# A change to a kernel

A Trainium2 kernel in raw Bass. Each change is traced through the code before it is run; then its result is given, and at the end why.

## The inputs

From the reference program:

~~~python
kernel_name = 'mk_gnn_ffn_d1_gnn_r32_635c2d'
~~~

The reference program's inputs, by name, type and shape:

~~~text
x: float32 [10000, 512]
src: int32 [5000]
dst: int32 [5000]
edge_type_2: int32 [5000]
L0_gnn_basis1: float32 [30, 512, 512]
L0_gnn_att1: float32 [2, 30]
L0_gnn_gate_w1: float32 [2, 512, 1]
L0_gnn_root1: float32 [512, 512]
L0_gnn_bias1: float32 [512]
L0_gnn_basis2: float32 [30, 512, 512]
L0_gnn_att2: float32 [2, 30]
L0_gnn_gate_w2: float32 [2, 512, 1]
L0_gnn_root2: float32 [512, 512]
L0_gnn_bias2: float32 [512]
L0_ffn_gate_w: float32 [8, 512]
L0_ffn_gate_b: float32 [8]
L0_ffn_sw1: float32 [2, 64, 512]
L0_ffn_sb1: float32 [2, 64]
L0_ffn_sw2: float32 [2, 512, 64]
L0_ffn_sb2: float32 [2, 512]
L0_ffn_rw1: float32 [8, 64, 512]
L0_ffn_rb1: float32 [8, 64]
L0_ffn_rw2: float32 [8, 512, 64]
L0_ffn_rb2: float32 [8, 512]
~~~

## The kernel

This version passes the check below. Parts that the changes do not touch are left out, as marked.

~~~python
import itertools
from contextlib import ExitStack
import concourse.bass as bass
from concourse import mybir
F32 = mybir.dt.float32
F32R = mybir.dt.float32r
I32 = mybir.dt.int32
I16 = mybir.dt.int16
BF16 = mybir.dt.bfloat16
ALU = mybir.AluOpType
ACT = mybir.ActivationFunctionType
AX_X = mybir.AxisListType.X
P = 128
# ... lines 14 to 31 left out
def gnn_moe_kernel(nc, x, src, dst, etype, basis, att, gate_w, root, bias,
                   moe_gate_wT, moe_gate_b, w1T, sb1, rb1, w2T, sb2, rb2, out):
    N, H = x.shape
    E = src.shape[0]
    KC = H // P
    QT = 4
    NB = basis[0].shape[0]
    R = att[0].shape[0]
# ... lines 40 to 47 left out
    NPAIR = (E + R * (PW - 1)) // PW
    ET = 2 * NPAIR
# ... lines 50 to 65 left out
    A0, B0, L0, C0 = 0, NA, NA + ET, NT + ET
    D0, E0 = C0 + NC, C0 + NC + ET
# ... lines 68 to 84 left out
    records = nc.dram_tensor("records", (P * ET + P * EC, 2), I32, kind="Internal").ap()
    src_rows = nc.dram_tensor("src_rows", (ET, P), I16, kind="Internal").ap()
# ... lines 87 to 89 left out
    with ctx:
        base = nc.sbuf_base + (-nc.sbuf_base) % 64
        top = [base]
        def place(name, shape, dt=F32, at=None):
            size = 2 if dt in (I16, BF16) else 4
            for n in shape[1:]:
                size *= n
            if at is None:
                at = top[0]
                top[0] = at + size + (-size) % 32
            return nc.alloc_sbuf_tensor_at(name, shape, dt, offset=at), at + size + (-size) % 32
        def sb(name, shape, dt=F32):
            return place(name, shape, dt)[0]
        ident = sb("ident", [P, P])
        ones_lower = sb("ones_lower", [P, PW])
        ones, lower = ones_lower[:, 0:P], ones_lower[:, P:PW]
        before = sb("before", [P, P])
        gatew0_at = top[0]
        gatew = [sb(f"gatew{l}", [P, R, H]) for l in range(2)]
        bias_b = [sb(f"bias_b{l}", [P, H]) for l in range(2)]
        att_c = sb("att_c", [BP, 2, R])
        sub_mask = sb("sub_mask", [BP, ISUB])
        att_block = [sb(f"att_block{l}", [BP, 2, 32]) for l in range(2)]
        rel = sb("rel", [P, NPAIR + 1], I32)
        dst_slot = sb("dst_slot", [P, ET], I32)
        src_slot = sb("src_slot", [P, ET])
        src_row16 = sb("src_row16", [ET, P], I16)
        scat_slot = sb("scat_slot", [P, ET], I32)
        dups = sb("dups", [P, ET])
        trash_f = sb("trash_f", [P, ET])
        keep = sb("keep", [P, ET])
        bn = sb("bn", [P, 4, 2, 6])
        mv = sb("mv", [P, 4, 2, 2])
        rstd = sb("rstd", [P, 4, 2])
        nmr = sb("nmr", [P, 4, 2])
        ebn = sb("ebn", [P, 4, 6])
        emv = sb("emv", [P, 4, 2])
        erstd = sb("erstd", [P, 4, 1])
        enmr = sb("enmr", [P, 4, 1])
        logit = sb("logit", [P, 4])
        gate = sb("gate", [P, 4])
        e_type = sb("e_type", [ER, EC], I32)
        e_src = sb("e_src", [ER, EC], I32)
        e_dst = sb("e_dst", [ER, EC], I32)
        e_rec = sb("e_rec", [P, EC, 2], I32)
        e_zero = sb("e_zero", [ER, EC])
        e_scan = sb("e_scan", [ER, EC])
        e_f = sb("e_f", [ER, 4, EC])
        e_i = sb("e_i", [ER, 4, EC], I32)
        e_pos = sb("e_pos", [P, EC], I32)
        e_iota = sb("e_iota", [ER, EC])
# ... lines 141 to 146 stand in the diff
        gw = sb("gw", [P, KC, NE])
        gbias = sb("gbias", [P, 1])
        b1 = sb("b1", [P, 1])
        NR2 = NE + 2
        b2 = sb("b2", [P, H])
        b2lo = sb("b2lo", [P, H])
        b2r = sb("b2r", [P, H], F32R)
        lo_row = sb("lo_row", [P, 1])
        kinds = sb("kinds", [P, 6, NKIND])
        lim_base = sb("lim_base", [P, 2, NKIND])
        row_index = sb("row_index", [P, 2])
        token_base = sb("token_base", [P, QT])
        token_last = sb("token_last", [P, QLAST])
        valid = sb("valid", [P, QLAST])
        again_row = sb("again_row", [P, QLAST])
        hidden_part = sb("hidden_part", [P, 1])
        far_row = sb("far_row", [P, 2])
        out_row = sb("out_row", [P, 4, 2], I32)
        common = top[0]
        w1sh, e1 = place("w1sh", [P, KC, P], F32R, at=common)
        w1qh, e2 = place("w1qh", [P, KC, len(CHAIN), P], F32R, at=e1)
        w2l, e3 = place("w2l", [P, FC, H], F32R, at=e2)
        w2h, e4 = place("w2h", [P, FC, H], F32R, at=e3)
        w1sl, e5 = place("w1sl", [P, KC, P], F32R, at=e4)
        stage_w2, _ = place("stage_w2", [P, FC, H], at=e2)
        stage_w1s, _ = place("stage_w1s", [P, KC, P], at=e4)
        root1h, a1 = place("root1h", [P, KC, H], F32R, at=common)
        root1l, a2 = place("root1l", [P, KC, H], F32R, at=a1)
        basis_t, a3 = place("basis_t", [BP, 2, 4, H], at=a2)
        wevac, a4 = place("wevac", [P, 2, H], at=a3)
        th_b, a5 = place("th_b", [P, 2, H], F32R, at=a3)
        tl_b, a6 = place("tl_b", [P, 2, H], F32R, at=a5)
        assert e3 <= a3 <= e4
        late = max(e5, a4, a6)
        top[0] = late
        root2h, root2l = sb("root2h", [P, KC, H], F32R), sb("root2l", [P, KC, H], F32R)
        root2_end = top[0]
        w1ql, q1 = place("w1ql", [P, KC, len(CHAIN), P], F32R, at=root2_end)
        stage_w1q, _ = place("stage_w1q", [P, KC, len(CHAIN), P], at=root2_end)
        wrh, wrl = sb("wrh", [P, R * ISUB, H], F32R), sb("wrl", [P, R * ISUB, H], F32R)
        m_at = top[0]
        row_src = sb("row_src", [P, ET * P], I16)
        stage0, s1 = place("stage0", [P, KC, H], at=m_at)
        assert s1 <= top[0]
        late_out, _ = place("late_out", [P, 2, H], at=m_at)
        late_last, _ = place("late_last", [P, 2, H], at=m_at - 8 * H)
        xy_at = top[0]
        xin = sb("xin", [P, 4, 2, H])
        yout_at = top[0]
        yout = sb("yout", [P, 2, 2, H])
# ... lines 197 to 207 left out
        stage1, s2 = place("stage1", [P, KC, H], at=xe_at)
# ... lines 209 to 213 left out
        after = top[0]
# ... lines 215 to 217 left out
        is_kind = sb("is_kind", [P, 3 + QT, NKIND], BF16)
        pos = sb("pos", [P, 4, QT], I32)
        lim = sb("lim", [P, 2, 2, NKIND])
        pick = sb("pick", [P, NF, 6])
        pick_int = sb("pick_int", [1, NF, 4], I32)
        pick_key = sb("pick_key", [P, NKIND])
        pick_top = sb("pick_top", [P, 1])
        pick_all = sb("pick_all", [P, 6, NKIND])
        assert top[0] <= gatew0_at + 4 * R * H
        b1r = place("b1r", [P, len(CHAIN), P], F32R, at=gatew0_at + 4 * R * H)[0]
        top[0] = after
        stage0q, z1 = place("stage0q", [P, QT, XW], at=q1)
        stage1q, g1 = place("stage1q", [P, QT, XW], at=xe_at)
        stage2q, g1 = place("stage2q", [P, QT, XW], at=g1)
        stage3q, g1 = place("stage3q", [P, QT, XW], at=g1)
        tfull, g2 = place("tfull", [P, KC, QT * P], at=g1)
        lgt, g3 = place("lgt", [P, QT * P], at=g2)
        tth, t1 = place("tth", [P, 2, KC, FW], F32R, at=late)
        ttl, t2 = place("ttl", [P, 2, KC, FW], F32R, at=t1)
        xt0, x1 = place("xt0", [P, 2, XW], at=m_at + 2 * 4 * H)
        gelr, x2 = place("gelr", [P, 2, FW], at=x1)
        xt1, x3 = place("xt1", [P, 2, XW], at=xy_at)
        xt2, x4 = place("xt2", [P, 2, XW], at=x3)
        xt3, x5 = place("xt3", [P, 2, XW], at=x4)
        stage4q, x6 = place("stage4q", [P, QT, XW], at=x3)
        assert x6 == x5
        stage = (stage1q, stage2q, stage0q, stage3q, stage4q)
        xt = (xt0, xt1, xt2, xt3)
        gels, x6 = place("gels", [P, FW], at=x5)
        gsh, h1 = place("gsh", [P, FW], F32R, at=xn_at + 8 * H)
        gsl, h2 = place("gsl", [P, FW], F32R, at=h1)
        grh, h3 = place("grh", [P, 2, FW], F32R, at=h2)
        grl, h4 = place("grl", [P, 2, FW], F32R, at=h3)
        cwt, h5 = place("cwt", [P, 2, FW], F32R, at=h4)
        assert z1 <= m_at - 8 * H and t2 <= root2_end and x2 <= xy_at and x6 <= yout_at and h5 <= xe_at
        top[0] = g3
        gwp = sb("gwp", [P, KC, 32])
        qbn = sb("qbn", [P, 2, QT, 6])
        qmv = sb("qmv", [P, 2, QT, 2])
        qrstd = sb("qrstd", [P, 2, QT])
        qnmr = sb("qnmr", [P, 2, QT])
        qvar = sb("qvar", [P, 2, QT])
        lg = sb("lg", [P, 2, QT, NE])
        lg2 = sb("lg2", [P, 2, QT, NE])
        ex = sb("ex", [P, 2, QT, NE])
        sm = sb("sm", [P, QT])
        rc = sb("rc", [P, QT])
        kept = sb("kept", [P, QT, NE])
        mx8 = sb("mx8", [P, QT, 8])
        topv = sb("topv", [P, QT, 8])
        held = sb("held", [P, QT, 4])
        half = sb("half", [P, QT, 2])
        rank = sb("rank", [P, QT, NKIND])
        posf = sb("posf", [P, QT])
        assert top[0] <= scratch_at, (top[0], scratch_at)
        bank = [ctx.enter_context(nc.psum_tensor(f"bank{i}", [P, 512], F32)) for i in range(8)]
        tpb, outb, wb, cnt = bank[0:2], bank[2:4], bank[4:6], bank[6]
        downb, turnb = wb, [*tpb, cnt]
        def sem(name):
            return ctx.enter_context(nc.semaphore(name))
        s_edges = sem("edges_loaded")
        s_bias = sem("first_bias_loaded")
        s_small = sem("first_gates_loaded")
        s_gates2 = sem("second_gates_and_bias_loaded")
        s_root = [sem("root1_loaded"), sem("root2_loaded")]
        s_pool = sem("pool_consts")
        s_const = sem("consts_made")
        s_apart = [sem("vector_waited"), sem("gpsimd_waited")]
        s_zero_rows = sem("trash_rows_zeroed")
        s_chain = sem("vector_chain")
        s_rooth = sem("root_hi")
        s_rootl = sem("root_lo")
        s_cnt = sem("relation_counted")
        s_pos = sem("positions_known")
        s_fill = sem("records_filled")
        s_rec = sem("record_scattered")
        s_recl = sem("records_loaded")
        s_slots = sem("slots_unpacked")
        s_turned = sem("src_slots_turned")
        s_row16 = sem("src_rows_evacuated")
        s_srow = sem("src_rows_stored")
        s_srcb = sem("src_rows_broadcast")
        s_same = sem("same_known")
        s_sidx = sem("scatter_rows_known")
        s_xin = [sem(f"tile_pair_loaded{i}") for i in range(4)]
        s_stat = sem("stats_known")
        s_norm = sem("tile_normalised")
        s_tp = sem("transposed")
        s_hi = sem("hi_written")
        s_lo = sem("lo_written")
        s_mm = sem("product_done")
        s_y = sem("y_written")
        s_msg = sem("message_written")
        s_ystore = [sem(f"y_stored{i}") for i in range(2)]
        s_late = sem("late_rows_added")
        s_late2 = [sem(f"late_rows_added{i}") for i in range(6)]
        s_gx = [sem(f"gathered{i}") for i in range(6)]
        s_est = sem("edge_stats_known")
        s_xn = sem("edge_rows_normalised")
        s_gate = sem("gate_logit")
        s_sig = sem("gate_value")
        s_eh = sem("gated_hi")
        s_el = sem("gated_lo")
        s_scat = [sem(f"scattered{j}") for j in range(2)]
        s_bin = [sem(f"basis_loaded{i}") for i in range(2)]
        s_w = sem("w_rows_formed")
# ... lines 324 to 467 left out
        LAST_E = len(late2_steps) - 1
# ... lines 469 to 474 left out
        def stage_free(eng, q):
            if q == LEAD_GROUPS - 1:
                eng.wait_ge(s_tp, 2 * (NT + ET))
# ... lines 478 to 523 left out
        def wait_turn_bank(eng, part, n):
            if (part, n) not in PLACE:
                wait(eng, s_qtf, KC * n + part - 1)
                return
            place_ = PLACE[part, n]
            if place_ < 3:
                eng.wait_ge(s_lo, 2 * (NT + ET))
# ... lines 531 to 540 left out
            else:
                eng.wait_ge(s_qtf, KC * n + part + 1)
# ... lines 543 to 549 left out
        def _(sp):
# ... lines 551 to 653 left out
                    sp.dma_start(b2lo[96 + i * NR2 + NE:97 + i * NR2 + NE, :],
                                 rb1.rearrange("(a e) f -> a (e f)", a=1)).then_inc(s_sm2, 16)
                for i in range(3):
                    first = 3 * 32 + i * NR2
                    sp.dma_start(b2[first:first + NE, :], rb2).then_inc(s_sm2, 16)
                    if i < 2:
                        sp.dma_start(b2[first + NE:first + NR2, :], sb2).then_inc(s_sm2, 16)
            def load_down_experts():
                sp.wait_ge(s_mm, D0)
                sp.dma_start(stage_w2[:], w2T.rearrange("(c p) d -> p c d", p=P)).then_inc(s_stw, 16)
            def load_up_experts():
                rows = w1T.rearrange("(k p) f -> p k f", p=P)
                sp.dma_start(stage_w1s[:], rows[:, :, 0:P]).then_inc(s_stu, 16)
                sp.dma_start(stage_w1q[:, :, 0:4, :].rearrange("p k c f -> p k (c f)"), rows[:, :, P:FH]).then_inc(s_stu, 16)
            load_pair(SA, Pos(0))
            sp.dma_start(stage0[:], root[0].rearrange("(k p) o -> p k o", p=P)).then_inc(s_root[0], 16)
            for t, a in ((e_type, etype), (e_src, src), (e_dst, dst)):
                sp.dma_start(t[:], a.rearrange("(p c) -> p c", p=ER)).then_inc(s_edges, 16)
            load_pair(SA, Pos(1))
            load_bias(0, s_bias)
            for c in range(2):
                load_basis(0, Pos(c))
                load_pair(SA, Pos(2 + c))
            sp.wait_ge(s_const, 1)
            sp.dma_start(records[0:P * ET, :].rearrange("(p t) c -> p t c", p=P), fill_rec[:]).then_inc(s_fill, 16)
            walk(sp, SA, step)
            flush_stores(SA)
            for c in range(2):
                load_basis(1, Pos(c))
            zero_late_rows(1)
            for k in range(NKIND):
                for j in range(2):
                    first = HEAD + k * KIND + j * P
                    sp.dma_start(sorted_rows[first:first + P, :], zeros[:]).then_inc(s_pads, 16)
            walk(sp, SC, step)
            flush_stores(SC)
            load_down_experts()
            def load_group(q):
                stage_free(sp, q)
                sp.dma_start(stage_of(q)[:, 0:tiles_of(q), 0:H], q_rows(x, q)).then_inc(s_zin[q % 4], 16)
            def load_tile(i):
                q = group_of_pick(i)
                sp.wait_ge(s_pick, i + 1)
                for k in range(4):
                    wait(sp, s_sorted[k], 16 * sum(tiles_of(n) for n in range(k, q + 1, 4)))
                if i < 4:
                    sp.wait_ge(s_tp, 2 * (NT + ET))
                else:
                    sp.wait_ge(s_ost[i % 4], 32 * (i // 4))
# ... lines 703 to 715 stand in the diff
                if g < NG:
                    load_group(3)
            load_group(4)
            load_group(5)
            sp.wait_ge(s_pads, 16 * 2 * NKIND)
            load_tile(0)
            load_group(6)
            load_tile(1)
            load_group(7)
            sp.wait_ge(s_sorted[0], 16 * QT * 2)
            load_tile(2)
            for i in range(NF):
                if exists(i + 3):
                    load_tile(i + 3)
                if group_at(i, 15) is not None and group_at(i, 15) > 7:
                    load_group(group_at(i, 15))
            for i in range(4):
                sp.wait_ge(s_ost[i], 32 * len(range(i, NF, 4)))
        @block.gpsimd
        def _(pool):
            pool.memset(ident[:], 0.0).then_inc(s_pool, 1)
            pool.memset(ones[:], 1.0).then_inc(s_pool, 1)
            for l in range(2):
                for r in range(R):
                    pool.dma_start(att_c[:, l, r:r + 1],
                                   att[l][r].rearrange("(b a) -> b a", a=1).to_broadcast([NB, ISUB])
                                   .rearrange("b (s a) -> b s a", a=1)).then_inc(s_recl, 16)
            pool.memset(zeros[:], 0.0).then_inc(s_pool, 1)
            pool.memset(fill_rec[:], 0).then_inc(s_pool, 1)
            pool.iota(e_iota[:], [[1, EC]], base=0, channel_multiplier=EC,
                      allow_small_or_imprecise_dtypes=True).then_inc(s_pool, 1)
            pool.iota(t_iota[:], [[1, NPAIR + 1]], base=0, channel_multiplier=0,
                      allow_small_or_imprecise_dtypes=True).then_inc(s_pool, 1)
            pool.iota(trash_f[:].rearrange("p (u j) -> p u j", j=2), [[0, NPAIR], [P, 2]], base=TRASH, channel_multiplier=1,
                      allow_small_or_imprecise_dtypes=True).then_inc(s_pool, 1)
            pool.memset(lo_row[:], 1.0).then_inc(s_pool, 1)
            pool.memset(minus_half[:], -0.5)
            pool.memset(b2lo[:], 0.0).then_inc(s_pool, 1)
            pool.memset(b2[:], 0.0).then_inc(s_pool, 1)
            pool.memset(gbias[:], 0.0).then_inc(s_pool, 1)
            pool.wait_ge(s_pool, 11)
            pool.affine_select(out=ident[:], in_=ident[:], compare_op=ALU.not_equal, fill=1.0, base=0,
                               pattern=[[-1, P]], channel_multiplier=1).then_inc(s_pool, 1)
            pool.affine_select(out=lower[:], in_=ones[:], compare_op=ALU.is_gt, fill=0.0, base=0,
                               pattern=[[-1, P]], channel_multiplier=1).then_inc(s_pool, 1)
            pool.affine_select(out=before[:], in_=ones[:], compare_op=ALU.is_gt, fill=0.0, base=0,
                               pattern=[[1, P]], channel_multiplier=-1).then_inc(s_pool, 1)
            pool.iota(fill_rec[:, :, 0].rearrange("p (u j) -> p u j", j=2), [[0, NPAIR], [P, 2]], base=TRASH,
                      channel_multiplier=1).then_inc(s_pool, 1)
# ... lines 765 to 772 left out
            pool.iota(e_pos[:], [[1, EC]], base=P * ET, channel_multiplier=EC).then_inc(s_pool, 1)
# ... lines 774 to 797 left out
            def rstd_of(r, m, mean, var, key, index, done):
# ... lines 799 to 801 left out
                pool.tensor_tensor(r, r, minus_half[:, 0:n], ALU.pow).then_inc(key, 1)
# ... lines 803 to 825 left out
            pool.dma_start(rec[:], records[0:P * ET, :].rearrange("(p t) c -> p t c", p=P)).then_inc(s_recl, 16)
# ... lines 827 to 839 left out
            pool.dma_start(row_src[:],
                           src_rows.rearrange("(a t) p -> a (t p)", a=1).to_broadcast([P, ET * P])).then_inc(s_srcb, 16)
            kind_tables()
            def gather(pr):
                for e, t in ((pr.e, 2 * pr.u), (pr.e + 1, 2 * pr.u + 1)):
                    wait(pool, s_xn, e - 5)
# ... lines 846 to 863 left out
            def edge_root(pr):
                r = erstd[:, pr.two:pr.two + 2, 0]
                pool.wait_ge(s_ers, pr.U + 1)
                pool.tensor_tensor(r, r, minus_half[:, 0:2], ALU.pow).then_inc(s_erp, 1)
# ... lines 868 to 910 left out
            def group_rstd(q):
# ... lines 912 to 917 left out
                pool.tensor_tensor(r, v, minus_half[:, 0:n], ALU.pow).then_inc(s_qrs, 1)
# ... lines 919 to 1011 left out
        def _(act):
# ... lines 1013 to 1034 left out
            def edge_xn(pr):
                for e in (pr.e, pr.e + 1):
                    s = e % 4
                    wait(act, s_el, e - 3)
                    if pr.phase == SB:
                        wait(act, s_est, pr.U + 1)
                        act.activation(xn_e[:, s, :], gx[:, e % 6, :], ACT.Identity, bias=enmr[:, s, :],
                                       scale=erstd[:, s, :]).then_inc(s_xn, 1)
                    else:
# ... lines 1044 to 1046 left out
                        act.activation(xn_e[:, s, :], gx[:, e % 6, :], ACT.Relu).then_inc(s_xn, 1)
# ... lines 1048 to 1144 left out
                    rows = stage_of(q)[:, j, 0:H]
                    act.activation(rows, rows, ACT.Identity, bias=qnmr[:, s, j:j + 1],
                                   scale=qrstd[:, s, j:j + 1]).then_inc(s_qn, 1)
            def q_full(q, k):
                n = tiles_of(q) * P
                act.wait_ge(s_qtp, KC * q + k + 1)
                if k == 0:
                    wait(act, s_lg, q)
                act.activation(tfull[:, k, 0:n], turn_bank(k, q)[:, 0:n], ACT.Copy).then_inc(s_qtf, 1)
            def q_logits(q):
                n = tiles_of(q) * P
                act.wait_ge(s_lg, q + 1)
                wait(act, s_lgx, q)
                act.activation(lgt[:, 0:n], logit_bank(q)[:, 0:n], ACT.Identity, bias=gbias[:, 0:1]).then_inc(s_lgt, 1)
            def q_exp(q):
                n = tiles_of(q)
                act.wait_ge(s_l2, q + 1)
                act.activation(ex[:, :, 0:n, :], lg2[:, :, 0:n, :], ACT.Exp).then_inc(s_ex, 1)
            def f_hi(i, part):
                h = 0 if part == "a" else 1
                act.wait_ge(s_turn, 3 * i + h + 1)
                wait(act, s_ups, i - 1)
                act.activation(tth[:, i % 2, 2 * h:2 * h + 2, :].rearrange("p k t -> p (k t)"), turn_bank(part, i)[:],
                               ACT.Copy).then_inc(s_fhi, 1)
            def f_shares(i):
                act.wait_ge(s_turn, 3 * i + 3)
                wait(act, s_dn, 2 * (i - 1))
                act.activation(cwt[:, i % 2, :], turn_bank("x", i)[:, 0:FW], ACT.Copy).then_inc(s_cwt, 1)
            def gelu_routed(i):
                act.wait_ge(s_upr, i + 1)
                wait(act, s_gturn, i)
                act.activation(gelr[:].rearrange("p j f -> p (j f)"), outb[0][:], ACT.Gelu).then_inc(s_ger, 1)
            def gelu_shared(i):
                act.wait_ge(s_ups, i + 1)
                wait(act, s_gl, i)
                act.activation(gels[:], shared_bank, ACT.Gelu, bias=b1[:, 0:1]).then_inc(s_ges, 1)
            def shared_hi(i):
                act.wait_ge(s_ges, i + 1)
                wait(act, s_dn, 2 * i)
                act.activation(gsh[:], gels[:], ACT.Copy).then_inc(s_gh, 1)
            def routed_hi(i):
                act.wait_ge(s_gturn, i + 1)
                wait(act, s_dn, 2 * i)
                act.activation(grh[:].rearrange("p c t -> p (c t)"), turn_bank("g", i)[:], ACT.Copy).then_inc(s_grh, 1)
            for i in range(len(late2_steps)):
                if i + 1 < len(late2_steps):
                    hi(late2_steps[i + 1])
                if i == 0:
                    message(Pair(SD, NPAIR - 1), 1)
                if i < FC:
# ... lines 1195 to 1200 stand in the diff
            q_norm(1)
            q_logits(0)
            for k in range(KC):
                q_full(1, k)
            q_norm(2, range(2))
            q_exp(0)
            q_norm(2, range(2, QT))
            q_logits(1)
            for k in range(KC):
                q_full(2, k)
            q_exp(1)
            q_logits(2)
            q_norm(3, range(2))
            q_exp(2)
            q_norm(3, range(2, QT))
            for k in range(KC):
                q_full(3, k)
            q_logits(3)
            for n in range(FC + E_SPLITS, SPLITS):
# ... lines 1220 to 1230 stand in the diff
            for i in range(NF):
                q_turn, q_route = turned_in_slot(i), routed_in_slot(i)
                gelu_routed(i)
                if q_turn is not None:
                    q_full(q_turn, 0)
                    q_full(q_turn, 1)
                if q_route is not None:
                    q_logits(q_route)
                gelu_shared(i)
                shared_hi(i)
                routed_hi(i)
                if exists(i + 1):
                    f_hi(i + 1, "a")
                    f_hi(i + 1, "b")
                if q_turn is not None:
                    q_full(q_turn, 2)
                    q_full(q_turn, 3)
                if exists(i + 1):
                    f_shares(i + 1)
                if q_route is not None:
                    q_exp(q_route)
                q = group_at(i, 11)
                if q is not None and q > 5:
                    q_norm(q)
        @block.tensor
        def _(pe):
            def product(out_ap, hi_t, lo_t, hi_m, lo_m, ks, start=True, stop=True):
                ks = list(ks)
                for k in ks:
                    for a, b in ((hi_t, hi_m), (lo_t, hi_m), (hi_t, lo_m)):
                        first = start and k == ks[0] and a is hi_t and b is hi_m
                        last = stop and k == ks[-1] and b is lo_m
                        ins = pe.matmul(out_ap, a(k), b(k), start=first, stop=last)
                return ins
            pe.wait_ge(s_const, 1)
            pe.wait_ge(s_cnt, 1)
            pe.matmul(cnt[0:ER, 0:1], before[0:ER, 0:ER], e_scan[:, EC - 1:EC], start=True, stop=True)
            pe.matmul(cnt[:, 1:2], ones[0:ER, :], e_scan[:, EC - 1:EC], start=True, stop=True).then_inc(s_cnt, 1)
            def transpose(st):
                s = st.T.mod(2)
                wait(pe, s_lo, st.T.times(1, -1))
                if st.layer == 0:
                    wait(pe, s_norm, st.n.times(1, 1))
                    source = xn_a[:, st.t.mod(2), :]
                else:
                    if st.t.mod(2) == 0:
                        wait(pe, s_xin[st.gg.mod(4)], st.gg.div(4).times(16, 16))
                    source = xin[:, st.gg.mod(4), st.t.mod(2), :]
                for k in range(KC):
                    ins = pe.transpose(tpb[s][:, k * P:(k + 1) * P], source[:, k * P:(k + 1) * P], ident[:])
                ins.then_inc(s_tp, 1)
            def edge_turn(pr):
                wait(pe, s_same, 2 * pr.U + 2)
                wait(pe, s_el, pr.e + 2)
# ... lines 1285 to 1293 left out
            def multiply(st):
                s = st.T.mod(2)
                wait(pe, s_lo, st.T.times(1, 1))
                if st.phase == SL and st.t.k < NA + 2:
                    pe.wait_ge(s_msg, ET - 1 + st.t.k - NA)
# ... lines 1299 to 1301 left out
                product(out_bank(st)[:], lambda k: th_a[:, s, k * P:(k + 1) * P], lambda k: tl_a[:, s, k * P:(k + 1) * P],
                        lambda k: rh[:, k, :], lambda k: rl[:, k, :], range(KC)).then_inc(s_mm, 1)
            def edge_multiply(pr):
# ... lines 1305 to 1308 left out
                for j in range(2):
# ... lines 1310 to 1315 left out
                    product(outb[(pr.T + j) % 2][:], turned(th), turned(tl), w(wrh), w(wrl), range(KC)).then_inc(s_mm, 1)
# ... lines 1317 to 1326 left out
            def step(st):
                a1 = later(st, 1)
                lead = lead_in(st)
                if st.phase == SA and st.t.i is None and st.t.k == TURN_AT:
                    pe.wait_ge(s_slots, 2)
                    pe.transpose(bank[7][0:ET, 0:P], src_slot[:], ident[:]).then_inc(s_turned, 1)
# ... lines 1333 to 1373 left out
            def logits(q):
                pe.wait_ge(s_qtf, KC * q + KC)
# ... lines 1376 to 1379 left out
                for k in range(KC):
# ... lines 1381 to 1388 left out
            def count_ranks(q):
                pe.wait_ge(s_kind, q + 1)
                wait(pe, s_qpos, q)
                o = rank_bank(q)[:, 0:QT * NKIND]
                pe.matmul(o, before16[:], is_kind[:, 3:3 + QT, :].rearrange("p j b -> p (j b)"), start=True, stop=False)
                for k in range(3):
                    pe.matmul(o, ones16[:], is_kind[:, k:k + QT, :].rearrange("p j b -> p (j b)"), start=False, stop=k == 2)
                for j in range(QT):
                    ins = pe.matmul(rank_bank(q)[:, QT * NKIND:(QT + 1) * NKIND], ones16[:], is_kind[:, 3 + j, :],
                                    start=j == 0, stop=j == QT - 1)
                ins.then_inc(s_rank, 1)
# ... lines 1400 to 1413 left out
                ins.then_inc(s_turn, 1)
            def up_routed(i, j, slot):
                cols = slice(j * P, (j + 1) * P)
                if j == 0:
                    pe.wait_ge(s_flo, 2 * i + 2)
                    pe.wait_ge(s_cwt, i + 1)
                    if i:
                        pe.wait_ge(s_ger, i)
                    else:
                        pe.wait_ge(s_qtf, KC * LEAD_GROUPS)
                def w(t):
                    return lambda k: t[:, k, bass.ds(slot, 2), :].rearrange("p c f -> p (c f)")
                product(routed_bank(j), lambda k: tth[:, i % 2, k, cols], lambda k: ttl[:, i % 2, k, cols], w(w1qh), w(w1ql),
                        range(KC), stop=False)
                return pe.matmul(routed_bank(j), cwt[:, i % 2, cols], b1r[:, bass.ds(slot, 2), :].rearrange("p c f -> p (c f)"),
                                 start=False, stop=True)
            def up_shared(i):
                wait(pe, s_ges, i)
                product(shared_bank, lambda k: w1sh[:, k, :], lambda k: w1sl[:, k, :],
                        lambda k: tth[:, i % 2, k, :], lambda k: ttl[:, i % 2, k, :], range(KC)).then_inc(s_ups, 1)
            def turn_hidden(i):
                wait_turn_bank(pe, "g", i)
                b = turn_bank("g", i)
                for c, j in itertools.product(range(2), range(2)):
                    if j == 0:
                        pe.wait_ge(s_gs, 2 * i + c + 1)
                    ins = pe.transpose(b[:, c * FW + j * P:c * FW + (j + 1) * P], gelr[:, j, c * P:(c + 1) * P], ident[:])
                ins.then_inc(s_gturn, 1)
            def down_first(i, j):
                if i:
                    pe.wait_ge(s_oe, 2 * (i - 1) + j + 1)
                elif j == 0:
                    pe.wait_ge(s_y, 2 * NT)
                cols = slice(j * P, (j + 1) * P)
                pe.matmul(downb[j][:], cwt[:, i % 2, cols], b2r[:], start=True, stop=False)
                pe.wait_ge(s_gl, i + 1)
                product(downb[j][:], lambda k: gsh[:, cols], lambda k: gsl[:, cols], lambda k: w2h[:, k, :], lambda k: w2l[:, k, :],
                        [0], start=False, stop=False)
            def down_routed(i, j, chunks):
                pe.wait_ge(s_grl, i + 1)
                cols = slice(j * P, (j + 1) * P)
                def w(t):
                    return lambda k: t[:, bass.ds(chunks[k], 1), :].rearrange("p c d -> p (c d)")
                product(downb[j][:], lambda k: grh[:, k, cols], lambda k: grl[:, k, cols], w(w2h), w(w2l), range(2),
                        start=False).then_inc(s_dn, 1)
            def late2_step(e):
                st = late2_steps[e]
                if not is_tail(st):
                    transpose(Step(SE, st.t + 1))
                multiply(st)
# ... lines 1464 to 1473 stand in the diff
                q_transpose(q, 0)
                q_transpose(q, 1)
                logits_by_token(q - 1)
                if q > 1:
                    count_ranks(q - 2)
                q_transpose(q, 2)
                q_transpose(q, 3)
# ... lines 1481 to 1494 stand in the diff
            def picked(i):
                pe.wait_ge(s_pick, i + 1)
                tops = (len(CHAIN) - 2, FC - 1, FC - 1)
                return [pe.value_load(pick_int[0:1, i, c:c + 1], min_val=int(c > 1), max_val=tops[c - 1]) for c in (1, 2, 3)]
            chosen = picked(0)
            for i in range(NF):
                q_turn, q_route, q_rank = turned_in_slot(i), routed_in_slot(i), ranked_in_slot(i)
                slot, chunks = chosen[0], chosen[1:]
                for j in range(2):
                    ins = up_routed(i, j, slot)
                ins.then_inc(s_upr, 1)
                if q_rank is not None:
                    count_ranks(q_rank)
                if q_turn is not None:
                    q_transpose(q_turn, 0)
                    q_transpose(q_turn, 1)
                if q_route is not None:
                    logits(q_route)
                up_shared(i)
                turn_hidden(i)
                if exists(i + 1):
                    turn_tile(i + 1, "a")
                    turn_tile(i + 1, "b")
                if q_route is not None:
                    logits_by_token(q_route)
                for j in range(2):
                    down_first(i, j)
                if q_turn is not None:
                    q_transpose(q_turn, 2)
                    q_transpose(q_turn, 3)
                down_routed(i, 0, chunks)
                if exists(i + 1):
                    turn_tile(i + 1, "x")
                    chosen = picked(i + 1)
                down_routed(i, 1, chunks)
        @block.vector
        def _(dve):
            chained = [0]
            def link(ins):
                chained[0] += 1
                ins.then_inc(s_chain, 1)
                dve.wait_ge(s_chain, chained[0])
            def count_relation():
                dve.wait_ge(s_edges, 48)
                dve.wait_ge(s_const, 1)
                link(dve.tensor_scalar(e_zero[:], e_type[:], 0, None, ALU.is_equal))
                dve.tensor_tensor_scan(e_scan[:], ones[0:ER, 0:EC], e_zero[:], 0.0, ALU.mult, ALU.add).then_inc(s_cnt, 1)
                dve.tensor_copy(e_rec[0:ER, :, 0], e_src[:])
                link(dve.tensor_copy(e_rec[0:ER, :, 1], e_dst[:]))
# ... lines 1544 to 1553 left out
            def edge_positions():
# ... lines 1555 to 1563 left out
                dve.scalar_tensor_tensor(out=e_pos[0:ER, :], in0=e_i[:, 1, :], scalar=float(ET), in1=e_i[:, 2, :],
# ... lines 1565 to 1615 left out
            def edge_stats(pr):
                for e in (pr.e, pr.e + 1):
                    s = e % 4
                    wait(dve, s_gx[e % 6], 16 * (e // 6 + 1))
                    wait(dve, s_xn, e - 3)
# ... lines 1621 to 1632 left out
            def edge_gate(pr):
                r = dve.value_load(rel[0:1, pr.u:pr.u + 1], min_val=0, max_val=R - 1)
                for e in (pr.e, pr.e + 1):
                    s = e % 4
                    dve.wait_ge(s_xn, e + 1)
# ... lines 1638 to 1641 left out
            def edge_lo(pr):
                for j in range(2):
                    s = pr.two + j
                    dve.wait_ge(s_eh, pr.e + j + 1)
                    dve.scalar_tensor_tensor(out=el[:, j, :], in0=xn_e[:, s, :], scalar=gate[:, s:s + 1],
                                             in1=eh[:, j, :].bitcast(F32), op0=ALU.mult, op1=ALU.subtract).then_inc(s_el, 1)
            def edge_same(pr):
                if pr.U > 1:
                    dve.wait_ge(s_tp, pr.T - 2 if pr.u > 1 else (pr.u + 1) * 2 + B0 + ET - 4)
# ... lines 1651 to 1678 left out
            def scatter_rows():
                dve.wait_ge(s_dup, ET)
# ... lines 1681 to 1701 left out
            def step(st):
# ... lines 1703 to 1714 left out
                if st.t.i is None:
# ... lines 1716 to 1722 left out
                    if st.phase == SA and st.t.k == TURN_AT + 1:
                        dve.wait_ge(s_turned, 1)
                        dve.tensor_copy(src_row16[:], bank[7][0:ET, 0:P]).then_inc(s_row16, 1)
                    if st.phase == SA and st.t.k == REPEATS_AT:
                        dve.wait_ge(s_srcb, 16)
                    if st.phase == SA and REPEATS_AT <= st.t.k < REPEATS_AT + ET // 3:
# ... lines 1729 to 1731 left out
                    if st.phase == SA and st.t.k == REPEATS_AT + ET // 3:
# ... lines 1733 to 1796 left out
            def q_stats(q, js):
                s, n = q % 2, tiles_of(q)
                for j in js:
                    if j >= n:
                        continue
                    if j == 0:
                        dve.wait_ge(s_zadd[q % 4], 16 * (q // 4 + 1))
                    dve.bn_stats(qbn[:, s, j, :], stage_of(q)[:, j, 0:H]).then_inc(s_qbn, 1)
                if js[-1] == QT - 1:
                    dve.wait_ge(s_qbn, QT * q + n)
                    wait(dve, s_qx, 3 * (q - 1))
                    for j in range(n):
                        dve.bn_aggr(qmv[:, s, j, :], qbn[:, s, j, :]).then_inc(s_qag, 1)
            def route_a(q):
                n = tiles_of(q)
                dve.wait_ge(s_lgx, q + 1)
                parts = logit_bank(q)[:, 0:n * P].rearrange("p (j k e) -> p j e k", k=KC, e=32)[:, :, 0:NE, :]
# ... lines 1814 to 1892 left out
                dve.tensor_tensor(to[0], turn_bank(part, i)[:], to[1].bitcast(F32), ALU.subtract).then_inc(s_flo, 1)
            def weigh(i, c, chunk):
                dve.wait_ge(s_ger, i + 1)
                part = gelr[:, :, c * P:(c + 1) * P].rearrange("p j (e f) -> p j e f", e=2)
                share = xt[i % 4][:, :, bass.ds(2 * chunk + (WHOLE - 2), 2)].rearrange("p j (e a) -> p j e a", a=1)
                dve.tensor_tensor(part, part, share.to_broadcast([P, 2, 2, P // 2]), ALU.mult).then_inc(s_gs, 1)
            def shared_lo(i):
                dve.wait_ge(s_gh, i + 1)
                dve.tensor_tensor(gsl[:], gels[:], gsh[:].bitcast(F32), ALU.subtract).then_inc(s_gl, 1)
            def routed_lo(i):
                dve.wait_ge(s_grh, i + 1)
                to = [t[:].rearrange("p c t -> p (c t)") for t in (grl, grh)]
                dve.tensor_tensor(to[0], turn_bank("g", i)[:], to[1].bitcast(F32), ALU.subtract).then_inc(s_grl, 1)
            def f_out(i, j):
                dve.wait_ge(s_dn, 2 * i + j + 1)
                t = xt[i % 4]
                dve.scalar_tensor_tensor(out=t[:, j, 0:H], in0=t[:, j, 0:H], scalar=t[:, j, STD:STD + 1], in1=downb[j][:],
                                         op0=ALU.mult, op1=ALU.add).then_inc(s_oe, 1)
            lo(late2_steps[0])
            for e, st in enumerate(late2_steps):
                if not is_tail(st):
                    lo(Step(SE, st.t + 1))
                y_out(st)
                if e < FC:
                    expert_lo(e)
                if 2 <= e < 2 + E_SPLITS:
                    expert_lo(FC + e - 2)
                if e == 0:
                    up_bias_rows()
                if e == 1:
                    down_bias_rows()
                if e == 4:
                    router_tiles()
                if e == 7:
                    gate_tiles()
                    q_stats(0, range(QT))
                if e == 8:
                    q_stats(1, range(QT))
            dve.wait_ge(s_tp, 2 * (NT + ET))
            row_columns(stage4q).then_inc(s_qs, 1)
            q_stats(2, range(QT))
            route_a(0)
            q_stats(3, range(QT))
            route_b(0)
            sort_kinds(0)
            route_a(1)
            positions(0)
            route_b(1)
            sort_kinds(1)
            route_a(2)
# ... lines 1943 to 1951 stand in the diff
            route_b(3)
            sort_kinds(3)
            positions(3)
            pick_tile(1)
            pick_tile(2)
            for part in ("a", "b"):
                f_lo(0, part)
            q_stats(5, range(QT))
            route_a(4)
            route_b(4)
            sort_kinds(4)
            for i in range(NF):
                q_route, q_rank, q_first, q_more = routed_in_slot(i), ranked_in_slot(i), group_at(i, 12), group_at(i, 11)
                if i:
                    for j in range(2):
                        f_out(i - 1, j)
                chunks = [dve.value_load(pick_int[0:1, i, c:c + 1], min_val=1, max_val=FC - 1) for c in (2, 3)]
                for c in range(2):
                    weigh(i, c, chunks[c])
                if q_rank is not None:
                    positions(q_rank)
                shared_lo(i)
                routed_lo(i)
                if q_more is not None and q_more > 5:
                    q_stats(q_more, range(2, QT))
                if exists(i + 1):
                    f_lo(i + 1, "a")
                    f_lo(i + 1, "b")
                if q_route is not None:
                    route_a(q_route)
                for t in picked_in_slot(i):
                    pick_tile(t)
                if q_first is not None and q_first > 5:
                    q_stats(q_first, range(2))
                if q_route is not None:
                    route_b(q_route)
                    sort_kinds(q_route)
            for j in range(2):
                f_out(NF - 1, j)
def kernel(**inputs):
    import numpy as _np
    import concourse.bacc as _bacc
    from concourse import mybir as _mybir
    from concourse.bass_utils import run_bass_kernel_spmd as _run
    nc = _bacc.Bacc("TRN2", target_bir_lowering=False, num_devices=1)
    f = {k.replace("L0_", ""): _np.asarray(v) for k, v in inputs.items()}
    laid = {k: f[k] for k in ("x", "src", "dst", "edge_type_2", "gnn_basis1", "gnn_basis2", "gnn_att1", "gnn_att2",
                              "gnn_gate_w1", "gnn_gate_w2", "gnn_root1", "gnn_root2", "gnn_bias1", "gnn_bias2",
                              "ffn_gate_b", "ffn_sb1", "ffn_rb1", "ffn_sb2", "ffn_rb2")}
    d = f["x"].shape[1]
# ... lines 2002 to 2018 left out
~~~

## The check

Each version is built for the chip and then run in the instruction-level simulator with its race detector on. The run must end, and the outputs must be finite and agree with the reference within bounds. A version can fail by a data race, a semaphore race, a deadlock, NaN or inf, wrong values, a read of memory that it has not written, or a refusal by the build. The simulator fills memory that was never written with NaN and refuses most reads of bytes that still belong to an earlier tile.

## Change 1, to the kernel above

~~~diff
--- before.py
+++ after.py
@@ -141,6 +141,7 @@
         n_col = sb("n_col", [P, 4], I32)
         minus_half = sb("minus_half", [P, 4])
         n_colf = sb("n_colf", [P, 4])
+        warm = sb("warm", [P, 4])
         t_iota = sb("t_iota", [P, NPAIR + 1])
         fill_rec = sb("fill_rec", [P, ET, 2], I32)
         zeros = sb("zeros", [P, XW])
@@ -703,13 +704,10 @@
                 r = sp.value_load(pick_int[0:1, i, 0:1], min_val=0, max_val=XROWS - FW)
                 sp.dma_start(xt[i % 4][:], sorted_rows[bass.ds(r, FW), :].rearrange("(p j) w -> p j w", j=2))\
                     .then_inc(s_xt[i % 4], 16)
-            sp.wait_ge(s_xn, 2 * ET)
-            load_group(0)
-            sp.wait_ge(s_el, 2 * ET)
-            load_group(1)
             sp.wait_ge(s_mm, E0)
             load_up_experts()
-            load_group(2)
+            for q in range(3):
+                load_group(q)
             for g in range(NC // 2 + 4, NG + 1):
                 sp.wait_ge(s_tp, Step(SE, Pos(2 * (g - 4) + 1)).T.k + 1)
                 load_pair(SE, Pos(g))
@@ -1195,6 +1193,7 @@
                     expert_hi(i)
                 if 2 <= i < 2 + E_SPLITS:
                     expert_hi(FC + i - 2)
+            act.activation(warm[:], minus_half[:], ACT.Exp)
             q_norm(0)
             for k in range(KC):
                 q_full(0, k)
@@ -1220,11 +1219,11 @@
                 expert_hi(n)
             q_exp(3)
             q_norm(4)
-            for k in range(KC):
-                q_full(4, k)
             for part in ("a", "b"):
                 f_hi(0, part)
             f_shares(0)
+            for k in range(KC):
+                q_full(4, k)
             q_logits(4)
             q_exp(4)
             q_norm(5)
@@ -1464,10 +1463,11 @@
             def turn_group(q):
                 for k in range(KC):
                     q_transpose(q, k)
-            for e in range(LAST_E + 1):
+            for e in range(LAST_E):
                 late2_step(e)
             pe.wait_ge(s_msg, 2 * ET)
             turn_group(0)
+            late2_step(LAST_E)
             pe.wait_ge(s_qs, 1)
             logits(0)
             for q in (1, 2):
@@ -1481,14 +1481,14 @@
                 logits(q)
             logits_by_token(2)
             count_ranks(1)
+            count_ranks(2)
             turn_group(3)
-            count_ranks(2)
             logits(3)
             logits_by_token(3)
-            turn_group(4)
             count_ranks(3)
             for part in ("a", "b", "x"):
                 turn_tile(0, part)
+            turn_group(4)
             logits(4)
             logits_by_token(4)
             pe.wait_ge(s_ewl, FC + 1 + len(CHAIN))
@@ -1943,9 +1943,9 @@
             positions(1)
             route_b(2)
             sort_kinds(2)
-            q_stats(4, range(QT))
             positions(2)
             pick_tile(0)
+            q_stats(4, range(QT))
             route_a(3)
             for n in range(FC + E_SPLITS, SPLITS):
                 expert_lo(n)
~~~

### Trace

1. Hunks in order.
- New SBUF tile `warm` [P,4] F32.
- SP: the waits `s_xn 2*ET` and `s_el 2*ET` go; groups 0 and 1 load after `s_mm E0` and `load_up_experts`, with group 2.
- ACT: `Exp` from `minus_half` into `warm` before `q_norm(0)`.
- ACT: `f_hi(0)`, `f_shares(0)` precede `q_full(4)`.
- PE: `turn_group(0)` precedes `late2_step(LAST_E)`.
- PE: `count_ranks(2)` precedes `turn_group(3)`; tile 0's turns precede `turn_group(4)`.
- DVE: `q_stats(4)` follows `pick_tile(0)`.

2. `warm`: 4*4 = 16 bytes, padded to 32. Later addresses shift together; the overlay at `gatew0_at` lies before `warm`. The final total is not printed.

3. Exp operands: SBUF fp32 in and out, legal for ACT. `minus_half` is written by `pool.memset(minus_half[:], -0.5)` without an increment. Could ACT read it unordered? Later Pool memsets increment `s_pool`, Pool waits for 11, and Pool's `pow` feeds the `erstd` values that ACT consumed long before. GpSimd queues are FIFO and the same 128x4 partition mapping holds per core; completed later instructions cover the memset. Nothing reads `warm`.

4. Removed waits. Groups 0 and 1 go to `stage1q` and `stage2q` over the gathered edge rows. Does `s_mm >= E0` cover the readers? E0 = C0+NC+ET counts every layer-2 edge product. `edge_turn` waits `s_el` to `pr.e + 2`, reaching 2*ET on the last pair, and `edge_lo` reads `xn_e`, so `s_xn` is passed as well. PE completes in order. The single wait implies both removed ones.

5. Does the later load starve late steps? `s_mm E0` precedes all SE multiplies, and the `load_pair(SE, ...)` loop was already after that wait. No cycle appears on SP.

6. PE `turn_group(0)` before the last late step. It needs `q_norm(0)` on ACT, which follows the whole late2 loop. ACT's last `hi` is for `late2_steps[LAST_E]`; its transpose is issued in `late2_step(LAST_E-1)` by `transpose(Step(SE, st.t + 1))`. ACT can leave the loop.

7. `q_norm(0)` also needs statistics. DVE runs `q_stats(0)` at e==7, after `y_out(7)`. The branch e==8 supplies `q_stats(1)`, so LAST_E >= 8 and step 7's product is already issued. The old DVE order blocked at e==7 on `s_zadd[0]` before `y_out(8)`, so that add cannot need the last step. Pool's order between late additions and `group_rstd(0)` is in omitted lines; a cycle there cannot be excluded or shown.

8. Banks for that move. `pe.wait_ge(s_msg, 2 * ET)` remains first, and `up_routed(0)` waits `s_qtf >= KC*LEAD_GROUPS` before writing `outb[0]`: lead turns live in `outb`. Late outputs: `down_first` waits `s_y 2*NT` for `wb`, consistent with `wb`. The last multiply therefore uses another bank than group 0's turn, and `tpb` still holds only already transposed data. The exact bank helpers are omitted.

9. `count_ranks(2)` early waits `s_kind >= 3` and `s_qpos >= 2`. DVE reaches `sort_kinds(2)` through `route_a(2)`, `positions(1)`, `route_b(2)`. `positions(1)` needs `count_ranks(1)`, issued just before. `route_b(2)` needs `q_exp(2)`; ACT issues it between the halves of `q_norm(3)`, before `q_full(3)`, so `turn_group(3)` is not needed. The lead turns cycled both banks after `count_ranks(0)` and `count_ranks(1)` too, so `positions(2)` reading ranks meets neither bank of the lead turns.

10. Tile 0 before group 4. `turn_tile(0)` needs `load_tile(0)`: pick 1 and sorted rows. DVE now does `positions(2)`, `pick_tile(0)`, then `q_stats(4)`; neither of the first two needs group 4's statistics. SP loads groups 4 and 5 earlier, group 5 reusing group 0's stage. Its release does not visibly need `turn_group(4)`.

11. Turn banks. `PLACE < 3` waits `s_lo 2*(NT+ET)`, fitting a0, b0, x0 on `turnb`; group 4 uses the `outb` pair with its own `s_qtf` indices. ACT order `f_hi(0)`, `f_shares(0)`, `q_full(4)` matches PE order a, b, x, group 4. The opposite order on one engine alone would have closed a cycle; both moved.

12. `tth` overlays `root2h`, read by the last late multiply. `f_hi(0)` waits `s_turn`, raised by PE after that multiply; the Trainium skill states that matmuls complete in program order. `stage4q` overlays `xt2` and `xt3`: `load_tile(2)` waits `s_sorted[0] >= 16*QT*2`, group 4's sorting, which needs its logits and hence its turn.

13. No fault follows from the printed lines. The riskiest move is `turn_group(0)` ahead of the last late step, closed by `q_stats(0)` at e==7 and the earlier transpose, apart from Pool's unseen order. The forecast is a pass, with deadlock as the residual risk.

Verdict before the run: it passes the check (chance of passing: 77 in 100).

### Result

The version passed the check. It also gave the right result on a Trainium2 chip.

## Why change 1 passed

A near version failed with a data race:

~~~text
RaceCondition: Single-core race (core 0)
WRITE(warm_195) without proper synchronization with prior op READ(msg_144) that updates scattered1 to 672, but this WRITE only waited on scattered1 >= 640. The prior op is SDMA packets on SWDGE queue 0 (qPoolDynamic) engines 0,1,2,3,4,5,6,7,8,9,10,11,12,13,14,15 (#217 on engine 0).
Prior Instruction I-3292 :  PL DMACopy out=[dt.float32@z_set:[[512, 10256], [1, 512]]] in=[dt.float32@msg_144_set+1536:[[2048, 128], [1, 512]], dt.int32@scat_slot_64_set+41:[[42, 128], [1, 1]], R[Pool_last_index_3290]] queue=qPoolDynamic mode=Copy oob_is_err=True cce_op=AluOpType.add single_packet=False ant_dge_precooked=False  update:S[scattered1]+=16
[cut]
~~~

From that version to this one:

~~~diff
--- before.py
+++ after.py
@@ -142,4 +142,5 @@
         minus_half = sb("minus_half", [P, 4])
         n_colf = sb("n_colf", [P, 4])
+        warm = sb("warm", [P, 4])
         t_iota = sb("t_iota", [P, NPAIR + 1])
         fill_rec = sb("fill_rec", [P, ET, 2], I32)
@@ -269,5 +270,4 @@
         half = sb("half", [P, QT, 2])
         rank = sb("rank", [P, QT, NKIND])
-        warm = sb("warm", [P, 4])
         posf = sb("posf", [P, QT])
         assert top[0] <= scratch_at, (top[0], scratch_at)
~~~

The fragile point is the new ACT instruction `act.activation(warm[:], minus_half[:], ACT.Exp)`. It has no wait of its own and sits just before `q_norm(0)`, while the last edge messages may still be scattering. In this version `warm` is allocated beside `minus_half`, before `common = top[0]` and so below everything placed from `common` upwards. The overlay at `gatew0_at` lies lower still: its assert ends it at `gatew0_at + 4 * R * H`, within the `gatew` tiles, which come before `warm`. No earlier buffer shares its bytes, so the write needs no semaphore against an earlier user.

In the near version the same tile was allocated between `rank` and `posf`, after `top[0] = g3`. That region reuses bytes of earlier phases, here those of `msg_144`. The message names the pair: I-3292, a scatter on the Pool queue, reads `msg_144` and brings `scattered1` to 672. The write of `warm_195` was ordered only behind `scattered1` >= 640, so the increments from 640 to 672, two of 16, were not waited for.

The deciding rule comes from the code's placement and the message: a write into reused bytes must be ordered after the earlier tile's last DMA reader. The Trainium skill's DMA page agrees that a completion semaphore's full count is what orders such a transfer. Moving the allocation removes the shared bytes. The version with private bytes also gave the right result on the chip; the near version's result on the chip was not run.

The trace in hindsight. The forecast was right. Step 2 comes nearest to the deciding point, placing `warm` outside the `gatew0_at` overlay. It does not check the later overlays after `common` or the reuse after `top[0] = g3`, and step 3 checks the source `minus_half` but not earlier users of the destination bytes. One claim is too broad: step 11 says that the opposite order on one engine alone would have closed a cycle. That holds if only ACT moves: `f_hi(0)` then waits for a turn that PE issues after `turn_group(4)`, whose third transpose needs a bank that `q_full(4, 0)` frees behind `f_hi(0)`. If only PE moves, the printed lines show no cycle: on step 11's own reading of the banks, tile 0's turns wait for `s_lo` and not for `f_hi(0)`, so PE still reaches `turn_group(4)`. Recounted: 11 `s_pool` increments precede Pool's wait, `s_el` reaches 2*ET on the last pair, and `warm` takes 16 bytes padded to 32.

Step 7 rested on an inference about omitted Pool lines, step 8 on omitted bank helpers, step 10 on an omitted stage release and step 11 on omitted bank choice. The pass settles the doubt about a cycle over group 0's add and reports no bank conflict for the moved turns in the simulator.

To carry over. When a change adds a write with no wait of its own, check where its scratch tile is allocated: in a region that overlays earlier buffers, find the last DMA that reads those bytes and the wait that covers its final increment.
